# A change to a kernel

A Trainium2 kernel in raw Bass. Each change is traced through the code before it is run; then its result is given, and at the end why.

## The inputs

From the reference program:

~~~python
kernel_name = 'mk_recurrent_d2_jaxref_r8_53f242'
~~~

The reference program's inputs, by name, type and shape:

~~~text
L0_attn_x: float32 [8, 512, 128]
L0_attn_Wq: float32 [2, 128, 128]
L0_attn_Wk: float32 [128, 128]
L0_attn_Wv: float32 [128, 128]
L0_attn_Wo: float32 [128, 256]
L0_ffn_router_w: float32 [8, 128]
L0_ffn_w1_w: float32 [8, 512, 128]
L0_ffn_w1_b: float32 [8, 512]
L0_ffn_w2_w: float32 [8, 128, 512]
L0_ffn_w2_b: float32 [8, 128]
L0_ffn_wg_w: float32 [8, 512, 128]
L0_ffn_wg_b: float32 [8, 512]
L1_attn_conv_w: float32 [128, 7]
L1_attn_norm1_w: float32 [128]
L1_attn_norm2_w: float32 [128]
L1_attn_Wdecay: float32 [128, 128]
L1_attn_bdecay: float32 [128]
L1_attn_Wgate: float32 [128, 128]
L1_attn_bgate: float32 [128]
L1_attn_state_scale: float32 []
L1_attn_Wk: float32 [128, 32]
L1_attn_M: float32 [32, 32]
L1_attn_Wmem: float32 [32, 128]
L1_attn_mem_scale: float32 []
L1_attn_Wc: float32 [384, 128]
L1_attn_bc: float32 [128]
L1_attn_Wup: float32 [128, 512]
L1_attn_Wg: float32 [128, 512]
L1_attn_Wdown: float32 [512, 128]
L1_ffn_weight: float32 [128, 128]
L1_ffn_aux_weight1: float32 [128, 128]
L1_ffn_aux_weight2: float32 [128, 128]
L1_ffn_bias: float32 [128]
~~~

## The kernel

This version passes the check below. Parts that the changes do not touch are left out, as marked.

~~~python
from contextlib import ExitStack
import numpy as np
import concourse.bass as bass
from concourse import mybir
F32 = mybir.dt.float32
BF16 = mybir.dt.bfloat16
U32 = mybir.dt.uint32
I32 = mybir.dt.int32
ALU = mybir.AluOpType
ACT = mybir.ActivationFunctionType
AX = mybir.AxisListType
P = 128
NSEQ, SEQ = 8, 512
TPS = SEQ // P
NT = NSEQ * TPS
E, F = 8, 512
FC = F // P
TAPS = 7
PAD = TAPS - 1
SLOT_TILES = 2 * NT + E - 1
SLOTS = SLOT_TILES * P
ROW = P + 2
FILL = 9
# ... lines 24 to 27 left out
STEPS = [(3, 0), (0, 0), (3, 1), (0, 1), (2, 0), (1, 0), (2, 1), (1, 1)]
# ... lines 29 to 33 left out
SCAT_BURST = 4
# ... lines 35 to 37 left out
    return (SLOT_TILES + 1 - u) // 2
# ... lines 39 to 44 stand in the diff
C_PAD = C_TAG + 4 * NT
C_EXN = C_PAD + FILL
C_ALL = C_EXN + E
BELOW = -3.0e38
ULP_IS_P = P * 2.0 ** 23
V_N1, V_N2, V_BDEC, V_BGATE, V_BC, V_BF, V_CONV, V_ALL = 0, 1, 2, 3, 4, 5, 6, 6 + TAPS
def build(nc, t, out):
    ctx = ExitStack()
    with ctx:
        def sb(name, shape, dt=F32):
            return ctx.enter_context(nc.sbuf_tensor(name, shape, dt))
        def sem(name):
            return ctx.enter_context(nc.semaphore(name))
        X = sb("X", [P, NT, P])
        XR = sb("XR", [P, NT, ROW])
        XN = XR[:, :, 0:P]
        XNT = sb("XNT", [P, NT * P])
        SA = sb("SA", [P, NT, P])
        WGE = sb("WGE", [P, E, F])
        WB = WGE[:, 0:WBUFS, :]
        WU = WGE[:, WBUFS:WBUFS + 2, :]
        W1E = sb("W1E", [P, E, F])
        W2E = sb("W2E", [P, E, FC, P])
        SPARE = sb("SPARE", [P, E, F])
# ... lines 69 to 71 left out
        CST = sb("CST", [P, C_ALL])
        VEC = sb("VEC", [P, V_ALL])
        WQK = sb("WQK", [P, 3, P])
        ROUT = sb("ROUT", [P, E])
        VO = sb("VO", [P, 3, P])
        CVO = sb("CVO", [P, 2, P])
        YO = [sb(f"YO{u}", [P, P]) for u in range(2)]
        ROPE = sb("ROPE", [P, 4, SEQ])
# ... lines 80 to 84 left out
        WDN = sb("WDN", [P, FC, P])
# ... lines 86 to 94 left out
        ONB = sb("ONB", [P, P], BF16)
        HALF = sb("HALF", [P, NT])
        MEAN = sb("MEAN", [P, 1])
# ... lines 98 to 104 left out
        SLOT = sb("SLOT", [P, 2, NT], U32)
# ... lines 106 to 111 left out
            def take(self, *shape):
                n = int(np.prod(shape))
                v = self.over[:, self.at:self.at + n]
                self.at += n
                assert self.at <= self.size, self.at
                if len(shape) == 2:
                    v = v.rearrange("p (a b) -> p a b", a=shape[0])
                if len(shape) == 3:
                    v = v.rearrange("p (a b c) -> p a b c", a=shape[0], b=shape[1])
                return v
# ... lines 122 to 127 stand in the diff
        IXF = r.take(2, NT)
        SH = r.take(NT, E)
        SUME = r.take(NT)
# ... lines 131 to 136 stand in the diff
        SUMT = r.take(E)
        REM = r.take(E)
        TCN = r.take(E)
        CTL = r.take(E)
        POS = r.take(NT, E)
        PIC = r.take(2, NT * E)
        SLF = r.take(2, NT)
        CM2 = r1.take(SLOT_TILES, E)
        TEF = r1.take(SLOT_TILES)
        ONES = r1.take(E)
        ZERO = r1.take(FILL, ROW)
        WQS = r1.take(3, P)
# ... lines 149 to 152 left out
        rb = Region()
        QT, U = [None, None], [None, None]
        for u in (NB % 2, 1 - NB % 2):
            if u != NB % 2:
# ... lines 157 to 164 stand in the diff
        NM = rb.take(NS)
        DEN = rb.take(NS)
        RD = rb.take(NS)
        rc = Region()
        rc.at = kept_in_c
        XT = [rc.take(P) for _ in range(2)]
        ZB = [rc.take(FC, P) for _ in range(2)]
        HT = [rc.take(FC, P) for _ in range(2)]
        free = [w[:, e, :] for w in (WGE, SPARE) for e in range(E)]
        def take():
            return free.pop(0)
# ... lines 176 to 180 left out
        SQR = take()
        H2 = take()
        G1 = take()
        OF = take()
        LOC = take()
# ... lines 186 to 193 left out
        SSE, RS = (small[:, (16 + n) * TPS:(17 + n) * TPS] for n in range(2))
# ... lines 195 to 205 left out
        UU = W1E[:, 0:FC, :]
        SIL = W1E[:, FC:FC + 2, :]
        HP1 = W2E[:].rearrange("p e c d -> p (e c d)")[:, 0:PAD + SEQ]
        CUM = W2E[:].rearrange("p e c d -> p (e c d)")[:, 2 * SEQ:3 * SEQ + 1]
        MIXL = W2E[:].rearrange("p e c d -> p (e c d)")[:, 4 * SEQ:5 * SEQ]
        Y0 = XR[:].rearrange("p n d -> p (n d)")[:, 0:NT * P].rearrange("p (n d) -> p n d", d=P)
        Y1 = XNT[:].rearrange("p (n d) -> p n d", d=P)
        B = [ctx.enter_context(nc.psum_tensor(f"bank{i}", [P, 512], F32)) for i in range(8)]
        slots_x = nc.dram_tensor("slots_x", [SLOTS, ROW], F32, kind="Internal").ap()
        rows_y = nc.dram_tensor("rows_y", [2 * TOKENS + FILL * P, P], F32, kind="Internal").ap()
        ident = CST[:, C_ID:C_ID + P]
# ... lines 217 to 223 stand in the diff
        ld_l1 = sem("ld_l1")
        dve_own = sem("dve_own")
# ... lines 226 to 231 stand in the diff
        a_ve = sem("a_ve")
        a_xn = sem("a_xn")
# ... lines 234 to 239 stand in the diff
        r_exp = sem("r_exp")
        r_m = sem("r_m")
        r_cnt = sem("r_cnt")
        r_cnt_out = sem("r_cnt_out")
# ... lines 244 to 247 left out
        r_slot = sem("r_slot")
# ... lines 249 to 254 left out
        proj_free = sem("proj_free")
        qk_done = sem("qk_done")
# ... lines 257 to 261 left out
        pt_done = sem("pt_done")
# ... lines 263 to 275 left out
        c_ht = sem("c_ht")
# ... lines 277 to 291 stand in the diff
        d_f1, d_fg, d_g, d_u, d_sil, d_uu, d_dn, d_s, d_of, d_ot, d_out, d_st = (
# ... lines 293 to 309 left out
        def locals_done(b):
# ... lines 311 to 316 stand in the diff
        def roots_bank(b):
# ... lines 318 to 328 stand in the diff
        slots_x_b = slots_x.rearrange("(n r) d -> r n d", r=BLK)
        rows_y_t = rows_y[0:2 * TOKENS, :].rearrange("(k n p) d -> p k n d", k=2, p=P)
# ... lines 331 to 340 stand in the diff
            sp.dma_start(MWK[:, 0:32], t["m"]).then_inc(ld_l1, 16)
# ... lines 342 to 344 left out
            for n in range(8):
                first, end = FILL * n, min(FILL * (n + 1), SLOT_TILES)
                sp.dma_start(slots_x[first * P:end * P, :].rearrange("(p j) d -> p j d", p=P),
                             ZERO[:, 0:end - first, :]).then_inc(zero_out, 16)
# ... lines 349 to 360 left out
                load_expert(n - PACE, n - PACE)
# ... lines 362 to 367 stand in the diff
            sp.wait_ge(proj_full, 4 * NB)
# ... lines 369 to 398 left out
                sp.wait_ge(c_st[u], 16 * stores(u))
# ... lines 400 to 406 stand in the diff
            for half in range(2):
                sp.wait_ge(d_out, NSEQ + half)
                sp.dma_start(out_r[:, half_tiles(half), :], X[:, half_tiles(half), :]).then_inc(d_st, 16)
            sp.wait_ge(d_st, 16 * (NSEQ + 1))
        @block.gpsimd
        def _(pool):
            pool.memset(ONB[:], 1.0).then_inc(one_set, 1)
# ... lines 414 to 432 stand in the diff
            pool.wait_ge(r_exp, 1)
            pool.wait_ge(r_gate0, 1)
            pool.tensor_tensor(GATE[1], DIF, GATE[0], ALU.mult).then_inc(r_gate1, 1)
# ... lines 436 to 438 left out
            pool.wait_ge(r_slot, 1)
            out_rows = [0]
            def send_rows(k, group):
                for n in range(group * SCAT_BURST, (group + 1) * SCAT_BURST):
                    pool.indirect_dma_start(
                        out=slots_x, out_offset=bass.IndirectOffsetOnAxis(ap=SLOT[:, k, n:n + 1], axis=0),
# ... lines 445 to 448 left out
            def second_tags(group):
                tiles = slice(group * SCAT_BURST, (group + 1) * SCAT_BURST)
                pool.tensor_copy(XR[:, tiles, P:], TAG[:, 1, tiles, :]).then_inc(tagged, 1)
# ... lines 452 to 462 stand in the diff
                pool.wait_ge(tagged, group + 3)
                send_rows(1, group + 1)
                landed()
            pool.wait_ge(scat, 16 * 2 * NT)
            pool.wait_ge(w_c3, 1)
            pool.wait_ge(w_am, TAPS - KEPT)
            pool.tensor_tensor(TAPW[:, PAD - KEPT, :], TAPW[:, PAD - KEPT, :], CHN[:, 0, :], ALU.add).then_inc(w_ready, 1)
            def rows_of(first, end, part):
                pool.wait_ge(tags_ld, 16 * part)
                pool.tensor_copy(DST[:, first:end], TAGS[:, first:end, 0]).then_inc(dst_set, 1)
# ... lines 473 to 483 left out
            def front(b):
                tiles = slice(b * TPS, (b + 1) * TPS)
                pool.wait_ge(d_g0, b + 1)
                pool.tensor_tensor(Y0[:, tiles, :], Y0[:, tiles, :], SA[:, tiles, :], ALU.mult).then_inc(d_sg, 1)
            def add_x(b):
                tiles = slice(b * TPS, (b + 1) * TPS)
# ... lines 490 to 513 left out
            def rms(b):
                pool.wait_ge(d_sse, b + 1)
# ... lines 516 to 522 stand in the diff
            pool.memset(ZERO1, 0.0).then_inc(d_zero, 1)
            pool.memset(HIGH, DECAY_HI).then_inc(d_zero, 1)
            pool.wait_ge(d_mo, 1)
            both(1)
            pool.wait_ge(d_x1, 1)
# ... lines 528 to 555 left out
        def _(pe):
            pe.wait_ge(one_set, 1)
            def keep_warm(bank, times):
                for _ in range(times):
# ... lines 560 to 566 stand in the diff
                    n = b * TPS + i
                    mm = pe.matmul(B[6][:, n * E:(n + 1) * E], XNT[:, n * P:(n + 1) * P], ROUT[:],
                                   start=True, stop=True)
                mm.then_inc(a_lg, 1)
            def transposes(b):
# ... lines 572 to 575 left out
                for i in range(TPS):
                    mm = pe.transpose(B[4 + b % 2][:, i * P:(i + 1) * P], XN[:, b * TPS + i, :], ident)
                mm.then_inc(a_tr, 1)
            def value_output():
                pe.wait_ge(ld_attn, 16 * N_ATTN)
                for h in range(2):
                    mm = pe.matmul(B[7][:, h * P:(h + 1) * P], VO[:, 0, :], VO[:, 1 + h, :], start=True, stop=True)
                mm.then_inc(vo_done, 1)
            def project(b, u, part):
# ... lines 585 to 599 stand in the diff
                            pe.wait_ge(proj_free, 4 * b + 3)
                        mm = pe.matmul(B[i // 2][:, (i % 2) * 2 * P:(i % 2 + 1) * 2 * P], xt[:, i * P:(i + 1) * P],
                                       CVO[:].rearrange("p h d -> p (h d)"), start=True, stop=True)
                mm.then_inc(proj_full, 1)
            def scores(b, u, k):
                i, h = STEPS[k]
                if k == 0:
                    pe.wait_ge(qk_done, 3 * b + 3)
# ... lines 608 to 610 left out
                bank = B[2 + k % 2]
                pe.matmul(bank[:, 0:(i + 1) * P], QT[u][h][:, i * P:(i + 1) * P], QT[u][2][:, 0:(i + 1) * P],
                          start=True, stop=False)
                pe.matmul(bank[:, i * P:(i + 1) * P], identb, maskb, start=False, stop=True).then_inc(s_full, 1)
            def turn(b, k):
# ... lines 616 to 625 stand in the diff
                for j in range(i + 1):
                    mm = pe.transpose(B[4 + k % 2][:, j * P:(j + 1) * P], PR[k % 2][:, j * P:(j + 1) * P], ident)
                mm.then_inc(t_done, 1)
            def weigh(b, u, k):
                i, h = STEPS[k]
                n = NS * b + k
                pe.wait_ge(pt_done, n + 1)
# ... lines 633 to 639 stand in the diff
# ... lines 640 to 643 left out
                for j in range(i + 1):
                    mm = pe.matmul(reg, PT[k % 2][:, j * P:(j + 1) * P], U[u][:, j, h * P:(h + 1) * P],
                                   start=(j == 0), stop=(j == i))
# ... lines 647 to 662 stand in the diff
                    if not (first and k < 1):
                        turn(b if k >= 1 else b - 1, (k - 1) % NS)
                    if not (first and k < 2):
# ... lines 666 to 670 left out
            def composite(step):
                if step == 0:
                    pe.wait_ge(ld_l1, 16 * N_L1)
# ... lines 674 to 682 left out
                if step == 2:
                    pe.wait_ge(w_c2, 1)
                    pe.wait_ge(w_gf, 1)
                    pe.matmul(B[7][:, 2 * P:3 * P], MWK[:, 32:], CHN[0:32, 1, :], start=True, stop=True
                              ).then_inc(w_t3, 1)
            for b in range(NSEQ):
# ... lines 689 to 714 stand in the diff
# ... lines 715 to 717 left out
            def c_gate(j, u, q):
# ... lines 719 to 722 left out
                for c in range(FC):
                    mm = pe.matmul(B[1 + u][:, c * P:(c + 1) * P], WB[:, q, c * P:(c + 1) * P], XT[u],
                                   start=True, stop=True)
                mm.then_inc(c_g, 1)
            def c_up(j, u, q):
# ... lines 728 to 730 left out
                for c in range(FC):
                    mm = pe.matmul(B[3 + u][:, c * P:(c + 1) * P], WU[:, u, c * P:(c + 1) * P], XT[u],
                                   start=True, stop=True)
                mm.then_inc(c_h, 1)
            def c_down(j, u, e):
# ... lines 736 to 738 left out
                for c in range(FC):
                    mm = pe.matmul(B[5 + u][:, 0:P], HT[u][:, c, :], W2E[:, bass.ds(e, 1), c, :], start=(c == 0),
# ... lines 741 to 937 left out
        def _(dve):
            own = [0]
            def link(ins):
                own[0] += 1
# ... lines 942 to 956 stand in the diff
                dve.wait_ge(a_rstd, b + 1)
                dve.scalar_tensor_tensor(out=NMR[:, tiles], in0=MV[:, tiles, 0], scalar=-1.0, in1=RSTD[:, tiles],
# ... lines 959 to 1018 stand in the diff
                dve.reciprocal(GATE[0], SUME).then_inc(r_gate0, 1)
            def experts(part):
                if part == 0:
                    link(dve.tensor_tensor(CM2, CTL[:, None, :].broadcast_to([P, SLOT_TILES, E]),
                                           CST[:, C_TILE:C_TILE + SLOT_TILES, None].broadcast_to([P, SLOT_TILES, E]),
                                           ALU.is_le))
                if part == 1:
                    link(dve.tensor_reduce(TEF, CM2, AX.X, ALU.add))
                if part == 2:
                    dve.tensor_scalar(TEXP[:], TEF, float(E - 1), None, ALU.min).then_inc(r_texp, 1)
            def rope(b, u, part):
                rope_begin(b, part)
# ... lines 1031 to 1056 stand in the diff
                dve.wait_ge(pv_done, NS * b + (k + 1))
# ... lines 1058 to 1060 left out
                dve.scalar_tensor_tensor(out=SA[:, bass.ds(b * TPS + i, 1), :].rearrange("p a d -> p (a d)"), in0=reg,
                                         scalar=RD[:, k:k + 1], in1=O0[c], op0=ALU.mult, op1=ALU.add
                                         ).then_inc(o_done, 1)
            def row_max(b, k):
                i, _ = STEPS[k]
                dve.wait_ge(s_full, NS * b + (k + 1))
                dve.tensor_reduce(NM[:, k:k + 1], B[2 + k % 2][:, 0:(i + 1) * P], AX.X, ALU.max,
# ... lines 1068 to 1070 left out
                dve.reciprocal(RD[:, k:k + 1], DEN[:, k:k + 1]).then_inc(rd_done, 1)
# ... lines 1072 to 1083 stand in the diff
                        d_first_product()
                    if k in (5, 6):
# ... lines 1086 to 1095 stand in the diff
                        if k == 6:
# ... lines 1097 to 1099 left out
            def finish(b):
                denominator(b, NS - 1)
# ... lines 1102 to 1111 stand in the diff
                attend(i * 2 + 2, 0)
            finish(NB - 1)
            def c_out(j, q, e):
                u = q % 2
                dve.wait_ge(c_y, j + 1)
                dve.tensor_tensor(YB[u][:, None, :], B[5 + u][:, None, 0:P], B2E[:, bass.ds(e, 1), :], ALU.add
# ... lines 1118 to 1169 left out
            def tiles(b):
                return bass.ds(b * TPS, TPS)
            def d_early_gate(b):
                dve.wait_ge(d_th, b + 1)
                y = Y0[:, tiles(b), :]
# ... lines 1175 to 1181 stand in the diff
                dve.tensor_tensor(SA[:, 0:TPS, :], Y0[:, 0:TPS, :], SA[:, 0:TPS, :], ALU.mult).then_inc(d_sg, 1)
            def d_first_gate():
                dve.wait_ge(d_th, 1)
                dve.wait_ge(d_sg, 1)
                dve.scalar_tensor_tensor(out=Y0[:, 0:TPS, :], in0=SIL[:, 0, :].rearrange("p (i d) -> p i d", d=P),
                                         scalar=1.0, in1=SA[:, 0:TPS, :], op0=ALU.add, op1=ALU.mult).then_inc(d_g0, 1)
                dve.wait_ge(d_g0, 1)
# ... lines 1189 to 1396 left out
            for half in range(2):
                d_last_gate(half)
            for half in range(2):
                d_last_add(half)
        @block.scalar
        def _(act):
# ... lines 1403 to 1417 stand in the diff
                    act.wait_ge(w_t1, 1)
                    act.wait_ge(w_f1, 1)
                    act.activation(CHN[0:32, 0, :], B[7][0:32, 0:P], ACT.Copy).then_inc(w_c1, 1)
                    act.activation(CHN[:, 2, :], B[7][:, 3 * P:4 * P], ACT.Copy).then_inc(w_d1, 1)
                if step == 1:
                    act.wait_ge(w_t2, 1)
                    act.wait_ge(w_f2, 1)
                    act.activation(CHN[0:32, 1, :], B[7][0:32, P:2 * P], ACT.Copy).then_inc(w_c2, 1)
                    act.activation(GF[:], B[7][:, 0:P], ACT.Copy).then_inc(w_gf, 1)
                if step == 2:
                    act.wait_ge(w_t3, 1)
                    act.activation(CHN[:, 0, :], B[7][:, 2 * P:3 * P], ACT.Copy, scale=SCL[:, 1:2]).then_inc(w_c3, 1)
            for b in range(NSEQ):
# ... lines 1431 to 1440 stand in the diff
                if brought:
# ... lines 1442 to 1445 left out
            def exponent(b, k):
                i, _ = STEPS[k]
# ... lines 1448 to 1453 left out
            def turned(b, k):
                i, _ = STEPS[k]
# ... lines 1456 to 1468 left out
            def values(b, u):
                act.wait_ge(proj_full, 4 * b + 4)
                act.activation(U[u][:, 0:2, :], B[0][:].rearrange("p (i d) -> p i d", i=2), ACT.Copy)
                act.activation(U[u][:, 2:4, :], B[1][:].rearrange("p (i d) -> p i d", i=2), ACT.Copy
                               ).then_inc(proj_free, 1)
            def attend(b, u, first=False, last=False):
                for k in range(NS):
# ... lines 1476 to 1479 left out
                    if k == 0 and not first:
                        head0(b - 1, 3)
                    exponent(b, k)
# ... lines 1483 to 1488 stand in the diff
                                           scale=VEC[:, V_CONV + j:V_CONV + j + 1]).then_inc(w_am, 1)
                    if last:
# ... lines 1491 to 1494 left out
                if not last:
                    values(b + 1, 1 - u)
            def finish(b):
# ... lines 1498 to 1511 stand in the diff
# ... lines 1512 to 1515 left out
            def c_up_weights(j, u, e):
                if not (isinstance(j, int) and j < 2):
                    act.wait_ge(c_h, j - 1)
                act.activation(WU[:, u:u + 1, :], SPARE[:, bass.ds(e, 1), :], ACT.Copy).then_inc(c_wu, 1)
# ... lines 1520 to 1754 left out
~~~

## The check

Each version is built for the chip and then run in the instruction-level simulator with its race detector on. The run must end, and the outputs must be finite and agree with the reference within bounds. A version can fail by a data race, a semaphore race, a deadlock, NaN or inf, wrong values, a read of memory that it has not written, or a refusal by the build. The simulator fills memory that was never written with NaN and refuses most reads of bytes that still belong to an earlier tile. The race detector takes semaphore waits and drains, with what follows from them, as order. Queue order serves between TensorE's matmuls and transposes, except in the row-tile case below; on another engine it does not order a compute instruction's write after an earlier compute instruction's read, whatever the distance. It also counts as data races, when nothing orders them, two engines on one PSUM bank and 32-partition quadrant, reads included; two matmuls from different row tiles of one tiling mode into one bank and quadrant; and two Pool instructions in which different Q7 cores both read or both write the same 16 partitions, the cores being counted from each operand's start partition. A wait on an engine's compute instruction covers its earlier compute instructions. Most reads of SBUF or PSUM bytes last written under another tensor's name are refused, padding included.

## Change 1, to the kernel above

~~~diff
--- before.py
+++ after.py
@@ -39,6 +39,8 @@
 NB = NSEQ - 1
 LOCAL = 6
 KEPT = 4
+ROPE_AT = [(1, 3, 5), (1, 4, 6)]
+PROJECT_AT = [(1, 3, 5, 7), (1, 4, 6, 7)]
 COMBINE_AFTER = {2: 0, 3: 1, 6: 2, 7: 3}
 C_ID, C_MASK, C_LOW, C_RESET, C_TILE = 0, 128, 256, 384, 384 + E * (NT + 1)
 C_TAG = C_TILE + SLOT_TILES
@@ -122,6 +124,7 @@
         r = Region(W2E[:].rearrange("p e c d -> p (e c d)"), E * F)
         r1 = Region(W1E[:].rearrange("p e f -> p (e f)"), E * F)
         ST = r.take(NT, 6)
+        LGS = r.take(NT, E)
         LG2 = r.take(NT, E)
         HIT = r.take(NT, E)
         TOP = r.take(2, NT)
@@ -131,6 +134,8 @@
         DIF = r.take(NT)
         OH = r.take(2, NT * E)
         MB = r.take(NT * E // 2).bitcast(BF16)
+        PIC4 = r.take(NT * E // 2)
+        PIC2 = r.take(NT * E // 4)
         LOWER = r.take(NT, E)
         TOTS = r.take(E, NT + 1)
         EXB = r.take(E, NT + 1)
@@ -157,8 +162,7 @@
                 kept_in_c = rb.at
             QT[u] = [rb.take(SEQ) for _ in range(3)]
             U[u] = rb.take(TPS, 2 * P)
-        RT1 = rb.take(SEQ)
-        RT2 = rb.take(SEQ)
+        RT = [[rb.take(SEQ) for _ in range(2)] for _ in range(2)]
         PR = [rb.take(SEQ) for _ in range(2)]
         PT = [rb.take(SEQ) for _ in range(2)]
         O0 = [rb.take(P) for _ in range(4)]
@@ -217,7 +221,8 @@
         identb = BFC[:, 0, :]
         maskb = BFC[:, 1, :]
         lowb = BFC[:, 2, :]
-        ld_x = [sem(f"ld_x{b}") for b in range(NSEQ)]
+        rows_in = [sem(f"rows_in{b}") for b in range(NSEQ)]
+        ld_first = sem("ld_first")
         ld_const = sem("ld_const")
         ld_attn = sem("ld_attn")
         ld_moe = sem("ld_moe")
@@ -226,6 +231,7 @@
         pool_own = sem("pool_own")
         prep = sem("prep")
         one_set = sem("one_set")
+        a_st = sem("a_st")
         a_mv = sem("a_mv")
         a_rstd = sem("a_rstd")
         a_nmr = sem("a_nmr")
@@ -234,6 +240,11 @@
         a_tr = sem("a_tr")
         a_xnt = sem("a_xnt")
         a_lg = sem("a_lg")
+        lg_out = sem("lg_out")
+        r_own = sem("r_own")
+        r_scan = sem("r_scan")
+        r_top = sem("r_top")
+        r_mask = sem("r_mask")
         vo_done = sem("vo_done")
         cvo_done = sem("cvo_done")
         r_sh = sem("r_sh")
@@ -277,15 +288,13 @@
         c_y = sem("c_y")
         c_yo = sem("c_yo")
         c_st = [sem("c_st0"), sem("c_st1")]
-        done = sem("done")
         w_t1, w_c1, w_t2, w_c2, w_t3, w_c3, w_f1, w_d1, w_f2, w_ready = (
             sem(n) for n in ("w_t1", "w_c1", "w_t2", "w_c2", "w_t3", "w_c3", "w_f1", "w_d1", "w_f2", "w_ready"))
         w_am = sem("w_am")
         w_gf = sem("w_gf")
         table_used = sem("table_used")
-        d_gat = [sem(f"d_gat{b}") for b in range(NSEQ)]
-        d_mo, d_g0, d_sg, d_x1, d_mv, d_r, d_xn, d_tr, d_xnt, d_ht = (
-            sem(n) for n in ("d_mo", "d_g0", "d_sg", "d_x1", "d_mv", "d_r", "d_xn", "d_tr", "d_xnt", "d_ht"))
+        d_mo, d_g0, d_sg, d_x1, d_mv, d_xn, d_tr, d_xnt, d_ht = (
+            sem(n) for n in ("d_mo", "d_g0", "d_sg", "d_x1", "d_mv", "d_xn", "d_tr", "d_xnt", "d_ht"))
         d_dg, d_td, d_tg, d_cum, d_w, d_v, d_sta, d_comb, d_taps, d_mix, d_sq, d_ss, d_sse, d_rs, d_bc, d_h2 = (
             sem(n) for n in ("d_dg", "d_td", "d_tg", "d_cum", "d_w", "d_v", "d_sta", "d_comb", "d_taps", "d_mix",
                              "d_sq", "d_ss", "d_sse", "d_rs", "d_bc", "d_h2"))
@@ -311,6 +320,12 @@
             return (LOCAL - 1) * b
         def half_tiles(half):
             return slice(NT - TPS + half * TPS // 2, NT - TPS + (half + 1) * TPS // 2)
+        WIDE = [P, NT, E]
+        def by_expert(v):
+            return v.rearrange("p (n e) -> p n e", e=E)
+        numbers = CST[:, None, C_EXN:C_EXN + E].broadcast_to(WIDE)
+        def on_vector(b):
+            return 2 if b in (2, 5, 7) else 1
         LAST_DOWN, LAST_BACK = (7, 4), (5, 6)
         def mixed(b):
             return MIXL if b == NSEQ - 1 else MIX
@@ -318,11 +333,9 @@
             return 0 if b == NSEQ - 1 else 7
         def back_bank(b):
             return 1 if b == NSEQ - 2 else 5
-        def swapped(b, part):
-            return 2 + part % 2 if b == 0 else 1 - part % 2
         def half_cols(half):
             return slice(half * SEQ // 2, (half + 1) * SEQ // 2)
-        N_CONST, N_ATTN, N_MOE, N_L1, N_UP = 2, 4, 3 + 2 * E, 6, 3
+        N_CONST, N_ATTN, N_MOE, N_L1, N_UP = 1, 4, 3 + 2 * E, 6, 3
         x_in = t["x"].rearrange("(b i p) d -> b p i d", b=NSEQ, p=P)
         out_r = out.rearrange("(n p) d -> p n d", p=P)
         slots_x_t = slots_x.rearrange("(j p) d -> p j d", p=P)
@@ -331,10 +344,12 @@
         @block.sync
         def _(sp):
             for b in range(NSEQ):
-                sp.dma_start(X[:, b * TPS:(b + 1) * TPS, :], x_in[b]).then_inc(ld_x[b], 16)
+                sp.dma_start(X[:, b * TPS:(b + 1) * TPS, :], x_in[b]).then_inc(rows_in[b], 16)
                 if b == 0:
-                    sp.dma_start(CST[:], t["consts"]).then_inc(ld_const, 16)
-                    sp.dma_start(ROUT[:], t["router"]).then_inc(ld_const, 16)
+                    sp.dma_start(CST[:, 0:P], t["consts"][:, 0:P]).then_inc(ld_first, 16)
+                    sp.dma_start(ROUT[:], t["router"]).then_inc(ld_first, 16)
+                if b == 3:
+                    sp.dma_start(CST[:, P:], t["consts"][:, P:]).then_inc(ld_const, 16)
             for name, dst, count in (("wqk", WQK, ld_attn), ("wqs", WQS, ld_attn), ("rope", ROPE, ld_attn),
                                      ("vo", VO, ld_attn), ("vec", VEC, ld_l1), ("w3", W3, ld_l1), ("wmt", WMT, ld_l1)):
                 sp.dma_start(dst[:], t[name]).then_inc(count, 16)
@@ -362,6 +377,7 @@
             for e in range(E):
                 sp.wait_ge(proj_full, PACE + WBUFS + e)
                 sp.dma_start(SPARE[:, e, :], t["wgu"][:, e, F:2 * F]).then_inc(ld_moe, 16)
+            sp.wait_ge(r_slot, 2)
             for e in range(E):
                 sp.wait_ge(proj_full, PACE + WBUFS + E + e // 2)
                 sp.dma_start(W2E[:, e, :, :], t["w2"][:, e, :, :]).then_inc(ld_moe, 16)
@@ -400,7 +416,7 @@
             for b in range(NSEQ):
                 for k, y in ((0, Y0), (1, Y1)):
                     sp.dma_start(y[:, b * TPS:(b + 1) * TPS, :], rows_y_t[:, k, b * TPS:(b + 1) * TPS, :]
-                                 ).then_inc(d_gat[b], 16)
+                                 ).then_inc(rows_in[b], 16)
             with sp.Fori(0, NSEQ - 1) as b:
                 sp.wait_ge(d_out, b + 1)
                 sp.dma_start(out_r[:, bass.ds(b * TPS, TPS), :], X[:, bass.ds(b * TPS, TPS), :]).then_inc(d_st, 16)
@@ -414,19 +430,49 @@
             pool.memset(HALF[:], -0.5).then_inc(pool_own, 1)
             pool.memset(ONES[:], 1.0).then_inc(prep, 1)
             pool.memset(ZERO, 0.0).then_inc(zero_set, 1)
-            for b in range(NSEQ):
+            def roots(b):
                 tiles = slice(b * TPS, (b + 1) * TPS)
                 pool.wait_ge(a_ve, b + 1)
                 pool.wait_ge(pool_own, 1)
                 pool.tensor_tensor(RSTD[:, tiles], VE[:, tiles], HALF[:, tiles], ALU.pow).then_inc(a_rstd, 1)
-                if b == 0:
+            routed = [0]
+            def link(ins):
+                routed[0] += 1
+                ins.then_inc(r_own, 1)
+                pool.wait_ge(r_own, routed[0])
+            def turned_half(part):
+                pool.wait_ge(proj_free, part + 1)
+                pool.tensor_tensor(QT[0][part], RT[part % 2][0], RT[part % 2][1], ALU.subtract).then_inc(qk_done, 1)
+            def slots(k):
+                picked = PIC[:, k, :]
+                link(pool.tensor_tensor(picked, POS.rearrange("p n e -> p (n e)"), OH[:, k, :], ALU.mult))
+                four = PIC4.rearrange("p (n e) -> p n e", e=E // 2)
+                two = PIC2.rearrange("p (n e) -> p n e", e=E // 4)
+                each = by_expert(picked)
+                link(pool.tensor_tensor(four, each[:, :, 0:4], each[:, :, 4:8], ALU.add))
+                link(pool.tensor_tensor(two, four[:, :, 0:2], four[:, :, 2:4], ALU.add))
+                link(pool.tensor_tensor(SLF[:, k, :, None], two[:, :, 0:1], two[:, :, 1:2], ALU.add))
+                pool.tensor_copy(SLOT[:, k, :], SLF[:, k, :]).then_inc(r_slot, 1)
+            for b in range(NSEQ):
+                roots(b)
+                if b == 4:
                     pool.wait_ge(ld_const, 16 * N_CONST)
                     pool.wait_ge(zero_set, 1)
                     pool.tensor_copy(ZERO[:, :, P:P + 1], CST[:, C_PAD:C_PAD + FILL, None]).then_inc(zero_set, 1)
             pool.tensor_copy(BFC[:].rearrange("p a b -> p (a b)"), CST[:, 0:3 * P]).then_inc(prep, 1)
+            for part in range(3):
+                turned_half(part)
+            pool.wait_ge(lg_out, 1)
+            pool.wait_ge(r_top, 2)
+            pool.tensor_tensor(DIF, TOP[:, 1, :], TOP[:, 0, :], ALU.subtract).then_inc(r_sh, 1)
+            pool.tensor_tensor(SH, LGS, TOP[:, 0, :, None].broadcast_to(WIDE), ALU.subtract).then_inc(r_sh, 1)
             pool.wait_ge(ld_l1, 16 * N_L1)
             pool.tensor_scalar(WST[:], W3[:, 3, :], SCL[:, 0:1], 0.5, ALU.mult, ALU.mult).then_inc(w_ready, 1)
             pool.tensor_scalar(HB[:], VEC[:, V_BDEC:V_BGATE + 1], 0.5, None, ALU.mult).then_inc(w_ready, 1)
+            pool.wait_ge(r_cnt_out, 1)
+            pool.wait_ge(r_scan, 1)
+            link(pool.tensor_tensor(POS, LOWER, EXB[:, :, 0:NT].rearrange("p e n -> p n e"), ALU.add))
+            slots(0)
             pool.wait_ge(a_xn, NSEQ)
             pool.wait_ge(a_xn2, NSEQ)
             pool.wait_ge(a_tr, NSEQ)
@@ -452,11 +498,15 @@
             pool.wait_ge(tagged, 1)
             for group in range(0, NT // SCAT_BURST, 2):
                 send_rows(0, group)
+                if group == 0:
+                    slots(1)
                 landed()
                 send_rows(0, group + 1)
                 second_tags(group)
                 landed()
                 pool.wait_ge(tagged, group + 2)
+                if group == 0:
+                    pool.wait_ge(r_slot, 2)
                 send_rows(1, group)
                 second_tags(group + 1)
                 landed()
@@ -516,7 +566,7 @@
                 pool.tensor_tensor(RS, SSE, HALF[:, 0:TPS], ALU.pow).then_inc(d_rs, 1)
             def both(b):
                 tiles = slice(b * TPS, (b + 1) * TPS)
-                pool.wait_ge(d_gat[b], 16 * 2)
+                pool.wait_ge(rows_in[b], 16 * 3)
                 pool.tensor_tensor(Y0[:, tiles, :], Y0[:, tiles, :], Y1[:, tiles, :], ALU.add).then_inc(d_mo, 1)
             pool.memset(CUM[:, 0:1], 1.0).then_inc(d_zero, 1)
             pool.memset(HP1[:, 0:PAD], 0.0).then_inc(d_zero, 1)
@@ -560,7 +610,7 @@
                     pe.matmul(B[bank][:].rearrange("p (a b) -> p a b", b=P), ONB[:],
                               ONB[:, None, :].broadcast_to([P, 4, P]), start=True, stop=True)
             keep_warm(0, WARM_UP)
-            pe.wait_ge(ld_const, 16 * N_CONST)
+            pe.wait_ge(ld_first, 16 * 2)
             def router(b):
                 pe.wait_ge(a_xnt, b + 1)
                 for i in range(TPS):
@@ -585,15 +635,19 @@
                 xt = XNT[:, b * SEQ:(b + 1) * SEQ]
                 if part == 0:
                     pe.wait_ge(a_xnt, b + 1)
-                free = 4 * b + ({0: 0, 1: 1, 2: 2, 3: 3} if b == 1 else {0: 0, 1: 0, 2: 1, 3: 2})[part]
+                if part == 0 and b == 0:
+                    pe.wait_ge(ld_attn, 16 * N_ATTN)
+                free = 4 * b + {0: 0, 1: 0, 2: 1, 3: 2}[part]
                 if free > 0:
                     pe.wait_ge(proj_free, free)
+                if b == 1 and part == 1:
+                    pe.wait_ge(r_cnt_out, 1)
                 if part == 3 and b == 0:
                     pe.wait_ge(cvo_done, 1)
                 if part < 3:
                     mm = pe.matmul(B[part % 2][:], WQK[:, part, :], xt, start=True, stop=True)
-                    if b < 2:
-                        mm = pe.matmul(B[swapped(b, part)][:], WQS[:, part, :], xt, start=True, stop=True)
+                    if b == 0:
+                        mm = pe.matmul(B[2 + part % 2][:], WQS[:, part, :], xt, start=True, stop=True)
                 else:
                     for i in (2, 3, 0, 1):
                         if i == 0:
@@ -616,10 +670,7 @@
                 i, h = STEPS[k]
                 n = NS * b + k
                 if isinstance(b, int) and n == 0:
-                    keep_warm(4, 6)
-                if isinstance(b, int) and n in (2, 3):
-                    pe.wait_ge(pt_done, n - 1)
-                    keep_warm(4 + k % 2, 3)
+                    keep_warm(4, 4)
                 pe.wait_ge(exp_done, n + 1)
                 if not (isinstance(b, int) and n < 3):
                     pe.wait_ge(pt_done, n - 1)
@@ -633,7 +684,10 @@
                 if k == 0:
                     pe.wait_ge(proj_free, 4 * b + 4)
                 if isinstance(b, int) and n < 2:
-                    pe.wait_ge(r_sh if n == 0 else r_cnt_out, 1)
+                    if n == 0:
+                        pe.wait_ge(lg_out, 1)
+                    else:
+                        pe.wait_ge(w_c3, 1)
                 if h == 0:
                     c = TPS * b + {0: -1, 1: 0, 4: 1, 5: 2}[k]
                     if not (isinstance(c, int) and c <= 0):
@@ -647,16 +701,17 @@
                 mm.then_inc(pv_done, 1)
             def count():
                 pe.wait_ge(r_m, 1)
-                pe.wait_ge(w_c3, 1)
-                pe.wait_ge(one_set, 1)
                 pe.wait_ge(prep, 3)
-                pe.matmul(B[7][:, NT * E:2 * NT * E], ONB[:], MB, start=True, stop=True)
-                pe.matmul(B[7][:, 0:NT * E], lowb, MB, start=True, stop=True).then_inc(r_cnt, 1)
+                pe.wait_ge(proj_free, 4)
+                pe.matmul(B[1][:, NT * E:2 * NT * E], ONB[:], MB, start=True, stop=True)
+                pe.matmul(B[1][:, 0:NT * E], lowb, MB, start=True, stop=True).then_inc(r_cnt, 1)
             def attend(b, u, first=False, last=False):
                 for k in range(NS):
                     scores(b, u, k)
-                    if not last and k in (1, 3, 5, 7):
-                        project(b + 1, 1 - u, (k - 1) // 2)
+                    if b == 0 and k == 2:
+                        count()
+                    if not last and k in PROJECT_AT[b == 0]:
+                        project(b + 1, 1 - u, PROJECT_AT[b == 0].index(k))
                     if last and k == 1:
                         pe.wait_ge(c_yo, SLOT_TILES)
                         keep_warm(0, 5)
@@ -689,26 +744,21 @@
                 transposes(b)
                 if b == 0:
                     keep_warm(3, 6)
-                if 1 <= b <= 3:
-                    keep_warm(3, 3)
+                if 1 <= b <= 4:
+                    keep_warm(3, 2)
                 if b >= 1:
                     router(b - 1)
-                if b == 3:
+                if b == 6:
+                    project(0, 0, 0)
+                    project(0, 0, 1)
+                if b == 7:
                     value_output()
-                if b == 5:
-                    project(0, 0, 0)
             router(NSEQ - 1)
-            project(0, 0, 1)
             composite(0)
             project(0, 0, 2)
             composite(1)
             keep_warm(5, 3)
             composite(2)
-            pe.wait_ge(w_gf, 1)
-            pe.wait_ge(prep, 3)
-            keep_warm(5, 16)
-            count()
-            keep_warm(5, 4)
             project(0, 0, 3)
             attend(0, 0, first=True)
             for i in range(NB // 2):
@@ -942,15 +992,18 @@
                 ins.then_inc(dve_own, 1)
                 dve.wait_ge(dve_own, own[0])
             def stats(b):
-                dve.wait_ge(ld_x[b], 16)
+                dve.wait_ge(rows_in[b], 16)
                 for n in range(b * TPS, (b + 1) * TPS):
                     s = dve.bn_stats(ST[:, n, :], X[:, n, :])
-                link(s)
+                s.then_inc(a_st, 1)
+            def moments(b):
+                dve.wait_ge(a_st, b + 1)
                 for n in range(b * TPS, (b + 1) * TPS):
                     s = dve.bn_aggr(MV[:, n, :], ST[:, n, :])
                 s.then_inc(a_mv, 1)
+            def radicand(b):
+                tiles = slice(b * TPS, (b + 1) * TPS)
                 dve.wait_ge(a_mv, b + 1)
-                tiles = slice(b * TPS, (b + 1) * TPS)
                 dve.tensor_scalar(VE[:, tiles], MV[:, tiles, 1], LN_EPS, None, ALU.add).then_inc(a_ve, 1)
             def spread(b):
                 tiles = slice(b * TPS, (b + 1) * TPS)
@@ -959,60 +1012,53 @@
                                          op0=ALU.mult, op1=ALU.mult).then_inc(a_nmr, 1)
             def normalise(b):
                 dve.wait_ge(a_rstd, b + 1)
-                for n in range(b * TPS, b * TPS + 1):
+                for n in range(b * TPS, b * TPS + on_vector(b)):
                     s = dve.tensor_scalar(XN[:, n, :], X[:, n, :], MV[:, n, 0:1], RSTD[:, n:n + 1], ALU.subtract,
                                           ALU.mult)
                 s.then_inc(a_xn, 1)
             stats(0)
-            spread(0)
-            normalise(0)
+            moments(0)
+            radicand(0)
             stats(1)
-            for b in range(1, NSEQ):
-                if b + 1 < NSEQ:
+            for b in range(NSEQ):
+                if b >= 1 and b + 1 < NSEQ:
                     stats(b + 1)
                 spread(b)
+                if b + 1 < NSEQ:
+                    moments(b + 1)
                 normalise(b)
-            def by_expert(v):
-                return v.rearrange("p (n e) -> p n e", e=E)
-            def choose(k, lg):
-                top, index = TOP[:, k, :], IXF[:, k, :]
-                iexn = CST[:, None, C_EXN:C_EXN + E].broadcast_to([P, NT, E])
-                link(dve.tensor_reduce(top, lg, AX.X, ALU.max))
-                link(dve.tensor_tensor(HIT, lg, top[:, :, None].broadcast_to([P, NT, E]), ALU.is_equal))
-                link(dve.tensor_tensor(HIT, HIT, iexn, ALU.mult))
-                link(dve.tensor_reduce(index, HIT, AX.X, ALU.min))
-                link(dve.tensor_tensor(by_expert(OH[:, k, :]), iexn, index[:, :, None].broadcast_to([P, NT, E]),
+                if b + 1 < NSEQ:
+                    radicand(b + 1)
+            def choose(k):
+                logits = LG2 if k else LGS
+                if k == 0:
+                    dve.wait_ge(lg_out, 1)
+                dve.tensor_reduce(TOP[:, k, :], logits, AX.X, ALU.max).then_inc(r_top, 1)
+                dve.wait_ge(r_top, k + 1)
+                link(dve.tensor_tensor(HIT, logits, TOP[:, k, :, None].broadcast_to(WIDE), ALU.is_equal))
+                link(dve.tensor_tensor(HIT, HIT, numbers, ALU.mult))
+                link(dve.tensor_reduce(IXF[:, k, :], HIT, AX.X, ALU.min))
+            def mark(k):
+                link(dve.tensor_tensor(by_expert(OH[:, k, :]), numbers, IXF[:, k, :, None].broadcast_to(WIDE),
                                        ALU.is_equal))
-            def choose_both():
-                logits = by_expert(B[6][:, 0:NT * E])
-                dve.wait_ge(a_lg, NSEQ)
-                choose(0, logits)
-                link(dve.scalar_tensor_tensor(out=LG2, in0=by_expert(OH[:, 0, :]), scalar=BELOW, in1=logits,
-                                              op0=ALU.mult, op1=ALU.add))
-                choose(1, LG2)
-                dve.tensor_tensor(MB, OH[:, 0, :], OH[:, 1, :], ALU.add).then_inc(r_m, 1)
-                dve.tensor_tensor(SH, logits, TOP[:, 0, :, None].broadcast_to([P, NT, E]), ALU.subtract)
-                dve.tensor_tensor(DIF, TOP[:, 1, :], TOP[:, 0, :], ALU.subtract).then_inc(r_sh, 1)
-            def slots(part):
-                if part == 0:
-                    dve.wait_ge(r_cnt_out, 1)
-                    link(dve.tensor_reduce(SUMT, TOTS[:, :, 1:], AX.X, ALU.add))
-                    link(dve.tensor_scalar(REM, SUMT, (P - 1) / 2, ULP_IS_P, ALU.add, ALU.add))
-                    link(dve.tensor_scalar(TCN, REM, ULP_IS_P, None, ALU.subtract))
-                    dve.wait_ge(prep, 3)
-                    link(dve.tensor_tensor_scan(CTL, ONES, TCN, 0.0, ALU.mult, ALU.add))
-                    link(dve.tensor_tensor(TOTS[:, :, 0], CTL, TCN, ALU.subtract))
-                if part == 1:
-                    link(dve.tensor_tensor_scan(EXB.rearrange("p e n -> p (e n)"),
-                                                CST[:, C_RESET:C_RESET + E * (NT + 1)],
-                                                TOTS.rearrange("p e n -> p (e n)"), 0.0, ALU.mult, ALU.add))
-                    link(dve.tensor_tensor(POS, LOWER, EXB[:, :, 0:NT].rearrange("p e n -> p n e"), ALU.add))
-                if part == 2:
-                    link(dve.tensor_tensor(PIC, POS.rearrange("p n e -> p (n e)")[:, None, :].broadcast_to([P, 2, NT * E]),
-                                           OH, ALU.mult))
-                    link(dve.tensor_reduce(SLF.rearrange("p k n -> p (k n)"),
-                                           PIC.rearrange("p k (n e) -> p (k n) e", e=E), AX.X, ALU.add))
-                    dve.tensor_copy(SLOT[:], SLF).then_inc(r_slot, 1)
+                if k == 0:
+                    dve.scalar_tensor_tensor(out=LG2, in0=by_expert(OH[:, 0, :]), scalar=BELOW,
+                                             in1=LGS, op0=ALU.mult, op1=ALU.add
+                                             ).then_inc(r_mask, 1)
+                    dve.wait_ge(r_mask, 1)
+                else:
+                    dve.tensor_tensor(MB, OH[:, 0, :], OH[:, 1, :], ALU.add).then_inc(r_m, 1)
+            def offsets():
+                dve.wait_ge(r_cnt_out, 1)
+                link(dve.tensor_reduce(SUMT, TOTS[:, :, 1:], AX.X, ALU.add))
+                link(dve.tensor_scalar(REM, SUMT, (P - 1) / 2, ULP_IS_P, ALU.add, ALU.add))
+                link(dve.tensor_scalar(TCN, REM, ULP_IS_P, None, ALU.subtract))
+                dve.wait_ge(prep, 3)
+                link(dve.tensor_tensor_scan(CTL, ONES, TCN, 0.0, ALU.mult, ALU.add))
+                link(dve.tensor_tensor(TOTS[:, :, 0], CTL, TCN, ALU.subtract))
+                dve.tensor_tensor_scan(EXB.rearrange("p e n -> p (e n)"),
+                                       CST[:, C_RESET:C_RESET + E * (NT + 1)],
+                                       TOTS.rearrange("p e n -> p (e n)"), 0.0, ALU.mult, ALU.add).then_inc(r_scan, 1)
             def gates():
                 dve.wait_ge(r_exp, 1)
                 link(dve.tensor_reduce(SUME, SH, AX.X, ALU.add))
@@ -1031,26 +1077,28 @@
                 rope_end(b, u, part)
             def rope_begin(b, part):
                 tab = 2 if part == 2 else 0
-                m = 3 * b + part
                 dve.wait_ge(proj_full, 4 * b + (part + 1))
-                if m > 0:
-                    dve.wait_ge(qk_done, m)
                 bank = B[part % 2]
                 half = P // 2
-                dve.tensor_tensor(RT1, bank[:], ROPE[:, tab, :], ALU.mult)
-                if b < 2:
-                    dve.tensor_tensor(RT2, B[swapped(b, part)][:], ROPE[:, tab + 1, :], ALU.mult).then_inc(proj_free, 1)
-                else:
-                    dve.tensor_tensor(RT2[0:half], bank[half:P, :], ROPE[half:P, tab + 1, :], ALU.mult)
+                first, second = RT[part % 2 if b == 0 else 0]
+                if b == 0:
+                    if part == 2:
+                        dve.wait_ge(qk_done, 1)
+                    dve.tensor_tensor(first, bank[:], ROPE[:, tab, :], ALU.mult)
+                    dve.tensor_tensor(second, B[2 + part % 2][:], ROPE[:, tab + 1, :], ALU.mult).then_inc(proj_free, 1)
+                    return
+                dve.wait_ge(qk_done, 3 * b + part)
+                dve.tensor_tensor(first, bank[:], ROPE[:, tab, :], ALU.mult)
+                dve.tensor_tensor(second[0:half], bank[half:P, :], ROPE[half:P, tab + 1, :], ALU.mult)
             def rope_end(b, u, part):
                 tab = 2 if part == 2 else 0
                 bank = B[part % 2]
                 half = P // 2
-                if b >= 2:
-                    dve.tensor_tensor(RT2[half:P], bank[0:half, :], ROPE[0:half, tab + 1, :], ALU.mult
-                                      ).then_inc(proj_free, 1)
+                first, second = RT[0]
+                dve.tensor_tensor(second[half:P], bank[0:half, :], ROPE[0:half, tab + 1, :], ALU.mult
+                                  ).then_inc(proj_free, 1)
                 dve.wait_ge(proj_free, 4 * b + (part + 1))
-                dve.tensor_tensor(QT[u][part], RT1, RT2, ALU.subtract if b < 2 else ALU.add).then_inc(qk_done, 1)
+                dve.tensor_tensor(QT[u][part], first, second, ALU.add).then_inc(qk_done, 1)
             def combine(b, c):
                 k = {0: 2, 1: 3, 2: 6, 3: 7}[c]
                 i, _ = STEPS[k]
@@ -1072,12 +1120,16 @@
             def attend(b, u, first=False, last=False):
                 for k in range(NS):
                     row_max(b, k)
+                    if b == 0 and k == 0:
+                        choose(1)
+                    if b == 0 and k == 1:
+                        mark(1)
                     if not (first and k == 0):
                         denominator(b if k else b - 1, (k - 1) % NS)
-                    if b == 0 and k == 0:
+                    if b == 0 and k == 3:
+                        offsets()
+                    if b == 0 and k == 4:
                         gates()
-                    if b == 0 and 1 <= k <= 3:
-                        slots(k - 1)
                     if last and k == 4:
                         d_first_both()
                     if last and k == 5:
@@ -1086,10 +1138,10 @@
                         combine(b, k - 5)
                     if k in (1, 2) and not first:
                         combine(b - 1, k + 1)
-                    if k in (1, 3, 5) and not last:
-                        rope_begin(b + 1, (k - 1) // 2)
-                    if k in (2, 4, 6) and not last:
-                        rope_end(b + 1, 1 - u, (k - 2) // 2)
+                    if k in ROPE_AT[b == 0] and not last:
+                        rope_begin(b + 1, ROPE_AT[b == 0].index(k))
+                    if k - 1 in ROPE_AT[b == 0] and not last:
+                        rope_end(b + 1, 1 - u, ROPE_AT[b == 0].index(k - 1))
                     if b == 1 and k in (1, 3, 5):
                         experts((k - 1) // 2)
                     if last:
@@ -1102,10 +1154,10 @@
                 combine(b, 2)
                 combine(b, 3)
             dve.wait_ge(ld_attn, 16 * N_ATTN)
-            rope(0, 0, 0)
-            choose_both()
-            rope(0, 0, 1)
-            rope(0, 0, 2)
+            for part in range(3):
+                rope_begin(0, part)
+            choose(0)
+            mark(0)
             attend(0, 0, first=True)
             for i in range(NB // 2):
                 attend(i * 2 + 1, 1)
@@ -1175,7 +1227,7 @@
                 dve.scalar_tensor_tensor(out=y, in0=SIL[:, b, :].rearrange("p (i d) -> p i d", d=P), scalar=1.0, in1=y,
                                          op0=ALU.add, op1=ALU.mult).then_inc(d_g0, 1)
             def d_first_both():
-                dve.wait_ge(d_gat[0], 16 * 2)
+                dve.wait_ge(rows_in[0], 16 * 3)
                 dve.tensor_tensor(Y0[:, 0:TPS, :], Y0[:, 0:TPS, :], Y1[:, 0:TPS, :], ALU.add).then_inc(d_mo, 1)
             def d_first_product():
                 dve.wait_ge(d_mo, 1)
@@ -1403,15 +1455,18 @@
             act.wait_ge(one_set, 1)
             act.activation(MEAN[:], ONB[:, 0:1], ACT.Copy, scale=1.0 / P).then_inc(prep, 1)
             def normalise(b):
-                act.wait_ge(ld_x[b], 16)
+                act.wait_ge(rows_in[b], 16)
                 act.wait_ge(a_nmr, b + 1)
-                for n in range(b * TPS + 1, (b + 1) * TPS):
+                for n in range(b * TPS + on_vector(b), (b + 1) * TPS):
                     s = act.activation(XN[:, n, :], X[:, n, :], ACT.Identity, bias=NMR[:, n:n + 1],
                                        scale=RSTD[:, n:n + 1])
                 s.then_inc(a_xn2, 1)
             def transposed(b):
                 act.wait_ge(a_tr, b + 1)
                 act.activation(XNT[:, b * SEQ:(b + 1) * SEQ], B[4 + b % 2][:], ACT.Copy).then_inc(a_xnt, 1)
+            def logits_out():
+                act.wait_ge(a_lg, NSEQ)
+                act.activation(LGS.rearrange("p n e -> p (n e)"), B[6][:, 0:NT * E], ACT.Copy).then_inc(lg_out, 1)
             def composite(step):
                 if step == 0:
                     act.wait_ge(ld_l1, 16 * N_L1)
@@ -1431,10 +1486,10 @@
                 normalise(b)
                 if b >= 1:
                     transposed(b - 1)
-                if b == 4:
-                    act.wait_ge(vo_done, 1)
-                    act.activation(CVO[:].rearrange("p h d -> p (h d)"), B[7][:, 0:2 * P], ACT.Copy).then_inc(cvo_done, 1)
             transposed(NSEQ - 1)
+            logits_out()
+            act.wait_ge(vo_done, 1)
+            act.activation(CVO[:].rearrange("p h d -> p (h d)"), B[7][:, 0:2 * P], ACT.Copy).then_inc(cvo_done, 1)
             for step in range(3):
                 composite(step)
             def bring_table(func):
@@ -1483,6 +1538,10 @@
                     if not (first and k == 0):
                         turned(b if k else b - 1, (k - 1) % NS)
                     if isinstance(b, int) and b == 0:
+                        if k == 2:
+                            counted()
+                        if k == 3:
+                            exponents()
                         if k >= 4 and k - 4 + KEPT < TAPS:
                             j = k - 4 + KEPT
                             act.activation(TAPW[:, k - 4, :], W3[:, 2, :], ACT.Copy,
@@ -1498,14 +1557,14 @@
                 turned(b, NS - 1)
                 head0(b, 3)
                 bring_table(ACT.Gelu if b < NSEQ - 1 else ACT.Silu)
-            def routed():
-                act.wait_ge(r_sh, 1)
+            def counted():
+                act.wait_ge(r_cnt, 1)
+                act.activation(TOTS[:, :, 1:], B[1][:, NT * E:2 * NT * E].rearrange("p (n e) -> p e n", e=E), ACT.Copy)
+                act.activation(LOWER.rearrange("p n e -> p (n e)"), B[1][:, 0:NT * E], ACT.Copy).then_inc(r_cnt_out, 1)
+            def exponents():
+                act.wait_ge(r_sh, 2)
                 act.activation(SH, SH, ACT.Exp)
                 act.activation(DIF, DIF, ACT.Exp).then_inc(r_exp, 1)
-                act.wait_ge(r_cnt, 1)
-                act.activation(TOTS[:, :, 1:], B[7][:, NT * E:2 * NT * E].rearrange("p (n e) -> p e n", e=E), ACT.Copy)
-                act.activation(LOWER.rearrange("p n e -> p (n e)"), B[7][:, 0:NT * E], ACT.Copy).then_inc(r_cnt_out, 1)
-            routed()
             values(0, 0)
             attend(0, 0, first=True)
             for i in range(NB // 2):
~~~

### Trace

1. Hunks in order:
- ROPE_AT and PROJECT_AT: schedule tables indexed by `b == 0`.
- Region `r` (over W2E) gains LGS, PIC4 and PIC2; region `rb` turns RT1/RT2 into RT[2][2].
- `ld_x` and `d_gat` merge into `rows_in`. New semaphores are ld_first, a_st, lg_out, r_own, r_scan, r_top, r_mask. `done` and `d_r` go.
- N_CONST goes from 2 to 1. The CST load is split: columns 0:P and ROUT on ld_first, columns P: on ld_const after b == 3.
- W2E loads gain `sp.wait_ge(r_slot, 2)`; gathers count on rows_in.
- Pool takes the QT[0] subtractions, DIF, SH, POS and `slots(k)`; its ld_const wait moves to b == 4.
- PE waits on ld_first, projects parts 0 and 1 of b = 0 at b == 6, moves `value_output` to b == 7, and moves `count` to B[1] inside attend(0), k == 2.
- DVE splits stats/moments/radicand, choose/mark/offsets, and the rope.
- ACT copies logits to LGS, takes CVO after `logits_out`, and moves counted/exponents into attend.

2. Space in `r`, in floats: ST 192, LGS, LG2 and HIT 768, TOP and IXF 128, SH 256, SUME and DIF 64, OH 512, MB 128, PIC4 128, PIC2 64, LOWER 256, TOTS and EXB 528, four short vectors 32, POS 256, PIC 512, SLF 64. The total is 3888 of 4096, so it fits. `rb` grows by 1024 floats, but its size lies in left-out lines.

3. Does merging rows_in confuse waits? X adds 16 and the two gathers add 32. `stats` and ACT wait for 16, and the late readers wait for `16 * 3`. The gathers are issued long after the 16-waits have passed, and 48 needs all three transfers. This closes.

4. W2E loads against new tenants: `slots(1)` on Pool raises r_slot to 2 after the GATE[1] product, which waits r_exp and r_gate0. SH, DIF, POS, PIC and SLF are therefore finished. CTL is read at b == 1, k == 1, by `experts(0)`. CTL sits at floats 3048 to 3055, expert 5, whose load waits for proj_full at PACE + WBUFS + 10. A count of 11 is project(2) part 2, which waits proj_free 9 from DVE's k == 2 work, after CM2. This holds if PACE + WBUFS is at least 1, and WB needs at least one buffer.

5. Deadlock in attend(0)? DVE at k = 0 runs row_max then choose(1); at k = 1 it runs row_max then mark(1), which gives r_m. PE at k = 2 issues scores and then count, which needs r_m, prep 3 and proj_free 4. ACT at k = 2 runs exponent, turned and counted; PE's turn(1) follows count, so r_cnt comes first. DVE offsets at k = 3 needs r_cnt_out. PE project(1) part 1 at k = 4 waits r_cnt_out before overwriting B[1]. Pool's SH and DIF need r_top 2, raised at k = 0. No cycle appears.

6. Rope buffers for b = 0: parts 0 and 1 use RT[0] and RT[1]; part 2 reuses RT[0] after `dve.wait_ge(qk_done, 1)`. For b = 1, `qk_done` at 3 covers all three Pool subtractions. Pool waits `proj_free, part + 1`, which covers both products. These orders are complete.

7. Pool's new chain: each step of `slots` before the final copy into SLOT is linked through r_own, so PIC4, PIC2 and SLF are read after they are written. OH, EXB and LOWER come through r_scan and r_cnt_out. All operands are SBUF, which suits Pool, since the Trainium skill's PSUM page bars GpSimd from PSUM only.

8. The split of CST. The DMA writers are `sp.dma_start(CST[:, 0:P], ...).then_inc(ld_first, 16)` and `sp.dma_start(CST[:, P:], ...).then_inc(ld_const, 16)`. The readers of columns 0:P include PE's `ident`, covered by `pe.wait_ge(ld_first, 16 * 2)`. Pool also reads them: `pool.tensor_copy(BFC[:]..., CST[:, 0:3 * P])` spans columns 0 to 383, identity included. Does any Pool wait cover the first DMA?

Before that copy Pool waits on a_ve 1 to 8, pool_own, `ld_const, 16 * N_CONST` (now 16) and zero_set. ld_const covers columns P onward only. The old wait for 32 covered the whole of CST.

9. Could ld_first follow transitively? a_ve comes from DVE's `radicand`. Up to then DVE waits on rows_in, a_st, a_mv and a_rstd. a_rstd comes back from Pool itself, and none of these comes from PE, the printed waiter on ld_first. rows_in covers the X transfers, separate DMAs. `sp` issues the loads without waiting between them. The Trainium skill's DMA page says completion is not FIFO per issuing engine and that two DMAs on one engine or queue are not ordered; the full semaphore count of a given DMA is the order. So nothing printed orders the identity DMA's write before Pool's read. In time the DMA is far earlier, but the detector goes by semaphores, and Pool's part up to this copy stands complete in the print. This is an unordered DMA write and Pool read of CST[:, 0:P].

10. The moved CVO copy. `value_output` writes B[7][:, 0:2P] at b == 7. ACT reads it after `transposed(NSEQ - 1)` and `logits_out()`. PE continues with router(7), which waits a_xnt 8, raised by transposed(7), before the CVO read. Then `composite(0)` writes B[7], since ACT later reads `B[7][0:32, 0:P]` as its product. Previously the CVO read at b == 4 lay before a_xnt 8, so the router wait ordered it. Now that cover is gone, and only a cvo_done wait in left-out lines 674 to 682 could hold PE back; the printed one stands in project part 3, after all composites. Those lines are unseen, so this remains possible: PE writing B[7] while ACT reads it would be both an overwrite and a bank conflict.

11. Other places: logits leave B[6] before weigh through lg_out; weigh n == 1 waits w_c3 for B[7]; choose and mark are linked through r_top, r_mask and dve_own. None adds a fault.

12. Ranking: step 8 stands on every schedule, since Pool's wait lost the DMA carrying identity columns; step 10 points to the same class of failure. The main doubt is whether the detector treats DMAs of one queue as ordered. The forecast is a data race, met first at Pool's BFC copy or at composite(0) on B[7].

Verdict before the run: it fails with a data race (chance of passing: 23 in 100).

### Result

The version passed the check.

## Why change 1 passed

A near version failed with a data race:

~~~text
PsumBankConflict: PSUM bank conflict (core 0): DVE READ(bank6) and the earlier Activation READ(bank6) both use PSUM bank 6, partitions 0-31, and nothing orders them: the earlier instruction is Activation instruction #32 and engine DVE is only synchronized with Activation instructions through #31.
Prior Instruction I-5614 : ACT Activation wait:S[a_lg]>=8 out=[dt.float32@W2E_set+192:[[4096, 128], [1, 256]]] in=[dt.float32@bank6_set:[[512, 128], [1, 256]], 0, 1, 0] func=ActivationFunctionType.Copy  update:S[lg_out]++1
[cut]
~~~

From that version to this one:

~~~diff
--- before.py
+++ after.py
@@ -378,4 +378,5 @@
                 sp.wait_ge(proj_full, PACE + WBUFS + e)
                 sp.dma_start(SPARE[:, e, :], t["wgu"][:, e, F:2 * F]).then_inc(ld_moe, 16)
+            sp.wait_ge(r_slot, 2)
             for e in range(E):
                 sp.wait_ge(proj_full, PACE + WBUFS + E + e // 2)
@@ -686,5 +687,4 @@
                     if n == 0:
                         pe.wait_ge(lg_out, 1)
-                        pe.wait_ge(r_mask, 1)
                     else:
                         pe.wait_ge(w_c3, 1)
@@ -1031,7 +1031,7 @@
                     radicand(b + 1)
             def choose(k):
-                logits = LG2 if k else by_expert(B[6][:, 0:NT * E])
+                logits = LG2 if k else LGS
                 if k == 0:
-                    dve.wait_ge(a_lg, NSEQ)
+                    dve.wait_ge(lg_out, 1)
                 dve.tensor_reduce(TOP[:, k, :], logits, AX.X, ALU.max).then_inc(r_top, 1)
                 dve.wait_ge(r_top, k + 1)
@@ -1044,5 +1044,5 @@
                 if k == 0:
                     dve.scalar_tensor_tensor(out=LG2, in0=by_expert(OH[:, 0, :]), scalar=BELOW,
-                                             in1=by_expert(B[6][:, 0:NT * E]), op0=ALU.mult, op1=ALU.add
+                                             in1=LGS, op0=ALU.mult, op1=ALU.add
                                              ).then_inc(r_mask, 1)
                     dve.wait_ge(r_mask, 1)
@@ -1488,7 +1488,7 @@
                     transposed(b - 1)
             transposed(NSEQ - 1)
+            logits_out()
             act.wait_ge(vo_done, 1)
             act.activation(CVO[:].rearrange("p h d -> p (h d)"), B[7][:, 0:2 * P], ACT.Copy).then_inc(cvo_done, 1)
-            logits_out()
             for step in range(3):
                 composite(step)
~~~

The easiest place to break is bank 6, which ACT reads in `logits_out()` after `act.wait_ge(a_lg, NSEQ)`. In the near version DVE waited only for that `a_lg` and read `by_expert(B[6][:, 0:NT * E])` itself in `choose` and `mark`. The message shows ACT instruction I-5614, with `wait:S[a_lg]>=8`, reading bank 6 beside a DVE read that nothing orders. The DVE instruction is not named in the part of the message that is shown; it is likely one of the `choose(0)` reads. The deciding rule comes from the check, and the skill's PSUM page agrees: two engines on one bank and quadrant collide, reads included.

The passing version uses `logits = LG2 if k else LGS`, `dve.wait_ge(lg_out, 1)` and `in1=LGS`, so DVE reads only the SBUF copy, after ACT has finished with the bank.

The split CST load also holds. Both const DMAs come from `sp` and have 128 partitions, so by the skill's DMA page each should use k = 16 engines. Each increment lands only after that engine's earlier writes. The 16 on `ld_const` therefore covers the earlier `CST[:, 0:P]` too. That the detector applies this same rule is likely, not shown.

On a chip. No chip run of this version is shown, and a pass in the simulator leaves that open.

The trace in hindsight. Step 9 went wrong. It said "nothing printed orders the identity DMA's write before Pool's read", and step 12 made that a race "on every schedule". It assumed that a wait on the later DMA says nothing about the earlier. Step 8 had already made the same slip with "ld_const covers columns P onward only". The page's non-FIFO warning is illustrated by a later k = 1 DMA behind a k = 16 one; here the printed shapes have 128 partitions on both sides, and the page's strongly ordered increment gives the order through `pool.wait_ge(ld_const, 16 * N_CONST)`.

Step 10 left open CVO's read of `B[7]`; the run reported no fault there, and the wait that guards it is not printed.

Step 11 gave bank 6 one clause, "logits leave B[6] before weigh through lg_out", and passed over why DVE reads `LGS` after `lg_out`. The recounted 3888 floats and CTL at 3048 to 3055 are right.

To carry over. When a DMA is split over two semaphores on one queue, compare issue order and the engine count k of both before calling a wait on the later one insufficient. When a PSUM result gains a copying reader, check that every other engine reads the copy after its semaphore, or, if it reads the bank itself, is ordered with the copying read.
